# A change to a kernel

A Trainium2 kernel in Tile for eight cores. Each change is traced through the code before it is run; then its result is given, and at the end why.

## The inputs

From the reference program:

~~~python
kernel_name = 'mk_audio_tower_d1_tok_audfeat512_r4_7a1646'
~~~

The reference program's inputs, by name, type and shape, before any split over the cores:

~~~text
x: bfloat16 [16, 750, 64]
L0_tok_kernel: bfloat16 [9, 64, 128]
L0_tok_bias: bfloat16 [128]
L0_attn_Wqkv: bfloat16 [128, 384]
L0_attn_bqkv: bfloat16 [384]
L0_attn_Wout: bfloat16 [128, 128]
L0_attn_bout: bfloat16 [128]
L0_attn_ln_gamma: bfloat16 [128]
L0_attn_ln_beta: bfloat16 [128]
L0_attn_decay_logits: bfloat16 [8]
L0_ffn_W_router: bfloat16 [128, 32]
L0_ffn_b_router: bfloat16 [32]
L0_ffn_W_up: bfloat16 [8, 128, 341]
L0_ffn_b_up: bfloat16 [8, 341]
L0_ffn_W_down: bfloat16 [32, 341, 128]
L0_ffn_b_down: bfloat16 [32, 128]
~~~

## The kernel

This version passes the check below.

~~~python
import numpy as np
import concourse.bass as bass
import concourse.tile as tile
from concourse import mybir
from concourse.kernels.custom_comms import mesh
from concourse.libnrt import PhysicalAddress, get_dma_mask_from_physical, logical_to_physical_core_id
F32 = mybir.dt.float32
F16 = mybir.dt.float16
BF = mybir.dt.bfloat16
I32 = mybir.dt.int32
U32 = mybir.dt.uint32
ALU = mybir.AluOpType
ACT = mybir.ActivationFunctionType
AX = mybir.AxisListType
GROUPS = [list(range(8))]
NT = 12
TOPK = 371
NROW = 11872
RND = 7
EARLY = 4
NARM = 512
ORDER = (
    "1110540215412011004001242143214525041212410411013420420111032000210120201220222100302211110010120012"
    "0010223210312212031021103133001121133052123333330232300221030131301113333332031131322123303133332000"
    "231232020102210321313320223313200030332231322302003233233"
)
NA = (3, 3)
LAM_HALF = 1.0 / (1.0 + 1e-7)
FCH = ((0, 114), (114, 114), (228, 113))
def input_shard_spec():
    full = ("core_a", "core_b", "hbm")
    return {
        "x": (full, None, None),
        "L0_ffn_W_up": (full, None, None),
        "L0_ffn_b_up": (full, None),
        "L0_ffn_W_down": (full, None, None),
        "L0_ffn_b_down": (full, None),
    }
class InOrder:
    def __init__(self, tc, eng):
        self.tc, self.eng = tc, eng
    def __getattr__(self, name):
        f = getattr(self.eng, name)
        def call(*a, **k):
            return self.tc.keep_in_program_order(f(*a, **k))
        return call
def bcast_rows(ap, n):
    return ap.partition_broadcast(n)
def kernel(tc: tile.TileContext, ins: dict, outs: list) -> None:
    nc = tc.nc
    V, S, G, T, Y = nc.vector, nc.scalar, nc.gpsimd, nc.tensor, nc.sync
    out = outs[0]
    import ml_dtypes
    eye = np.eye(128, dtype=np.float32)
    pp = np.arange(128)
    band = np.zeros((128, 4, 128), np.float32)
    for t in range(128):
        for k in range(9):
            for b, off in ((0, 0), (1, 110)):
                r = t + k + off
                band[r % 128, 2 * b + r // 128 if r < 256 else 0, t] = 1.0
    band3 = np.zeros((128, 1, 128), np.float32)
    for t in range(128):
        for k in range(9):
            r = t + k + 110
            if r >= 256:
                band3[r - 256, 0, t] = 1.0
    for t in range(128):
        for k in range(9):
            r = t + k + 110
            if r >= 256:
                band[r % 128, 0, t] = 1.0 if (t <= r % 128 <= t + 8) else 0.0
    band = np.concatenate([band, band3], axis=1)
    cols = {}
    def pack(parts, dt):
        w = sum(v.shape[1] for v in parts.values())
        arr = np.zeros((128, w), np.float32)
        o = 0
        for k_, v in parts.items():
            arr[:, o : o + v.shape[1]] = v
            cols[k_] = (o, o + v.shape[1])
            o += v.shape[1]
        return arr.astype(dt)
    slot3 = np.arange(3)[None, :] * 128 + pp[:, None]
    ke = (pp // 16) % 4
    kk = pp // 64
    offs_np = np.concatenate(
        [(2 * np.arange(4)[None, :] + kk[:, None] + 1) * 8.0 ** -(r_ + 1) for r_ in range(RND)], axis=1
    )
    one = np.ones((128, 1))
    hm = (pp[:, None] // 16 == np.arange(8)[None, :]).astype(np.float32)
    cf32 = pack(
        {
            "eye32": eye,
            "pcol": pp[:, None],
            "vm1": np.where(pp[:, None] >= 102, -1.0, 0.0),
            "islot1": slot3 + 1,
            "junkrow": NROW + slot3,
            "offs": np.concatenate([offs_np, one * 8.0 ** -(np.arange(RND)[None, :] + 1)], axis=1),
            "ubsel": 1.0001 * (kk[:, None] == 0) * (pp[:, None] % 16 == 2) * (ke[:, None] == ke[None, :]),
            "esel": (ke[:, None] == np.arange(4)[None, :]) * (pp[:, None] % 16 == 0) * (kk[:, None] == 0),
            "parity": (pp[:, None] // 16 % 2 == np.arange(2)[None, :]),
            "blkm32": np.repeat(hm, 17, axis=1),
            "cutc": one * (TOPK - 0.5 - np.array([[0] * 4 + [1024] * 8])),
        },
        np.float32,
    )
    carry_np = np.ones((1, 4, 96))
    carry_np[:, :, 0] = 0
    cf16 = pack(
        {
            "eye16": eye,
            "causal": pp[:, None] <= pp[None, :],
            "su16": pp[:, None] < pp[None, :],
            "iota384": one * np.arange(384)[None, :],
            "iota_c": one * (1 + np.arange(96)[None, :]),
            "zero96": np.zeros((128, 96)),
        },
        np.float16,
    )
    same = ke[:, None] == ke[None, :]
    cbf = pack(
        {
            "sel0": same * (kk[:, None] == 0),
            "sel1": same * (kk[:, None] == 1),
            "nsel0": -0.5 * same * (kk[:, None] == 0),
            "nsel1": -0.5 * same * (kk[:, None] == 1),
            "negm": np.where(pp[:, None] <= pp[None, :], 0.0, -1e30),
        },
        ml_dtypes.bfloat16,
    )
    band_d = nc.inline_tensor(band.reshape(128, 640).astype(ml_dtypes.bfloat16), name="band_d")
    cf32_d = nc.inline_tensor(cf32, name="cf32_d")
    cf16_d = nc.inline_tensor(cf16, name="cf16_d")
    eyeb_d = nc.inline_tensor(eye.astype(ml_dtypes.bfloat16), name="eyeb_d")
    cbf_d = nc.inline_tensor(cbf, name="cbf_d")
    tab_d = nc.dram_tensor("tab_d", [1 + 128 * 96, 128], F16)
    ytab_d = nc.dram_tensor("ytab_d", [NROW + 384, 128], BF)
    h2_d = nc.dram_tensor("h2_d", [1484, 128], F16)
    import contextlib
    with contextlib.ExitStack() as es:
        es.enter_context(nc.allow_low_precision(reason="counts below 256 are exact in bfloat16"))
        cp = es.enter_context(tc.sbuf_pool(name="consts", bufs=1))
        wk = es.enter_context(tc.sbuf_pool(name="work", bufs=2))
        C32 = cp.tile([128, cf32.shape[1]], F32, name="C32")
        C16 = cp.tile([128, cf16.shape[1]], F16, name="C16")
        CB = cp.tile([128, cbf.shape[1]], BF, name="CB")
        def cst(t, k_):
            return t[:, cols[k_][0] : cols[k_][1]]
        eye16, causal, su16, iota384, iota_c, zero96 = (
            cst(C16, k_) for k_ in ("eye16", "causal", "su16", "iota384", "iota_c", "zero96")
        )
        sel0, sel1, nsel0, nsel1, negm = (cst(CB, k_) for k_ in ("sel0", "sel1", "nsel0", "nsel1", "negm"))
        eye32, pcol, vm1, islot1, junkrow, offs, ubsel, esel, parity, blkm32, cutc = (
            cst(C32, k_)
            for k_ in ("eye32", "pcol", "vm1", "islot1", "junkrow", "offs", "ubsel", "esel", "parity", "blkm32", "cutc")
        )
        with tc.psum_pool(name="psum1", bufs=8) as pp1:
            def ps(shape, dt=F32):
                return pp1.tile(shape, dt, name="ps", tag="ps")
            def bc_mid(ap, n):
                return ap.unsqueeze(1).to_broadcast([ap.shape[0], n, ap.shape[1]])
            def bc_last(ap, n):
                return ap.unsqueeze(len(ap.shape)).to_broadcast(list(ap.shape) + [n])
            x = ins["x"]
            x2 = cp.tile([128, 12, 128], BF, name="x2")
            V.memset(x2[64:128, 11, :], 0.0)
            xt = x[:, :, :].flatten().tensor
            eyeb = cp.tile([128, 128], BF, name="eyeb")
            Y.dma_start(out=x2[:, 0:6, :], in_=bass.AP(xt, 0, [[64, 128], [8192, 6], [1, 128]]))
            Y.dma_start(out=eyeb[:], in_=eyeb_d[:, :])
            Y.dma_start(out=x2[:, 6:11, :], in_=bass.AP(xt, 6 * 8192, [[64, 128], [8192, 5], [1, 128]]))
            Y.dma_start(out=x2[0:91, 11, :], in_=bass.AP(xt, 11 * 8192, [[64, 91], [1, 128]]))
            Y.dma_start(out=x2[91:92, 11, 0:64], in_=bass.AP(xt, 1499 * 64, [[64, 1], [1, 64]]))
            Wc = cp.tile([128, 5, 128], BF, name="Wc")
            kf = ins["L0_tok_kernel"][:, :, :].rearrange("k c f -> (k c) f")
            V.memset(Wc[64:128, 4, :], 0.0)
            lgb = cp.tile([128, 1], BF, name="lgb")
            bandt = cp.tile([128, 5, 128], BF, name="bandt")
            Y.dma_start(out=bandt[:].rearrange("p a b -> p (a b)"), in_=band_d[:, :])
            Y.dma_start(out=Wc[:, 0:4, :], in_=kf[0:512].rearrange("(j p) f -> p j f", p=128))
            Y.dma_start(out=Wc[0:64, 4, :], in_=kf[512:576])
            G.dma_start(out=lgb[:], in_=bass.AP(ins["L0_attn_decay_logits"][:].tensor, 0, [[1, 8], [0, 16], [1, 1]]))
            btok = cp.tile([128, 128], BF, name="btok")
            G.dma_start(out=btok[:], in_=bcast_rows(ins["L0_tok_bias"][:], 128))
            Y.dma_start(out=C16[:], in_=cf16_d[:, :])
            Wqkv = cp.tile([128, 384], BF, name="Wqkv")
            Y.dma_start(out=Wqkv[:], in_=ins["L0_attn_Wqkv"][:, :])
            brow = cp.tile([2, 384], BF, name="brow")
            V.memset(brow[:, 0:256], 1.0)
            V.memset(brow[:, 256:384], 0.0)
            G.dma_start(out=brow[0:1, :], in_=ins["L0_attn_bqkv"][:].unsqueeze(0))
            one1 = cp.tile([128, 1], F32, name="one1")
            V.memset(one1[:], 1.0)
            neg1 = cp.tile([128, 1], F32, name="neg1")
            V.memset(neg1[:], -1.0)
            inv128 = cp.tile([128, 128], BF, name="inv128")
            V.memset(inv128[:], 1.0 / 128)
            ninv = cp.tile([2, 128], BF, name="ninv")
            V.memset(ninv[:], -1.0 / 128)
            Wz = cp.tile([128, 384], F16, name="Wz")
            Y.dma_start(out=C32[:], in_=cf32_d[:, :])
            Y.dma_start(out=CB[:], in_=cbf_d[:, :])
            Wob = cp.tile([128, 128], BF, name="Wob")
            Y.dma_start(out=Wob[:], in_=ins["L0_attn_Wout"][:, :])
            bob = cp.tile([1, 128], BF, name="bob")
            Y.dma_start(out=bob[:], in_=ins["L0_attn_bout"][:].unsqueeze(0))
            gam = cp.tile([128, 128], BF, name="gam")
            bet = cp.tile([128, 128], BF, name="bet")
            Y.dma_start(out=gam[:], in_=bcast_rows(ins["L0_attn_ln_gamma"][:], 128))
            Y.dma_start(out=bet[:], in_=bcast_rows(ins["L0_attn_ln_beta"][:], 128))
            Wr = cp.tile([128, 32], BF, name="Wr")
            Y.dma_start(out=Wr[:], in_=ins["L0_ffn_W_router"][:, :])
            brz = cp.tile([128, 32], BF, name="brz")
            V.memset(brz[:], 0.0)
            Y.dma_start(out=brz[0:1, :], in_=ins["L0_ffn_b_router"][:].unsqueeze(0))
            onesb = cp.tile([128, 128], BF, name="onesb")
            V.memset(onesb[:], 1.0)
            ones16 = cp.tile([128, 128], F16, name="ones16")
            V.memset(ones16[:], 1.0)
            ones128 = cp.tile([128, 128], F32, name="ones128")
            G.memset(ones128[:], 1.0)
            half = cp.tile([128, 12], F32, name="half")
            nhalf = cp.tile([128, 3], F32, name="nhalf")
            V.memset(half[:], 0.5)
            V.memset(nhalf[:], -0.5)
            bup16 = cp.tile([114, 3], BF, name="bup16")
            V.memset(bup16[:], 0.0)
            zero = cp.tile([128, 1532], BF, name="zero")
            V.memset(zero[:], 0.0)
            aT = cp.tile([114, 4, 3, 384], F16, name="aT")
            V.memset(aT[:, :, 2, :], 1.0)
            bout = cp.tile([128, 128], F16, name="bout")
            V.memset(bout[:], 0.0)
            rs2 = cp.tile([128, 2, 13], BF, name="rs2")
            V.memset(rs2[:, :, 12:13], 0.0)
            vx = cp.tile([128, NT, 8, 17], F16, name="vx")
            G.memset(vx[:, :, :, 16], 1.0 / 64)
            V, S, G, T = (InOrder(tc, e) for e in (V, S, G, T))
            lam = cp.tile([128, 1], F32, name="lam")
            iexp = cp.tile([128, 9], F32, name="iexp")
            pw = cp.tile([128, 9], F32, name="pw")
            qk32 = cp.tile([128, 2, 128], F32, name="qk32")
            qd = cp.tile([128, 128], F16, name="qd")
            kdp = cp.tile([128, 2, 128], F16, name="kdp")
            l128 = pw[:, 8:9]
            Wout = cp.tile([128, 128], F16, name="Wout")
            Wog = cp.tile([128, 128], F16, name="Wog")
            bog = cp.tile([128, 128], F16, name="bog")
            for n, v in enumerate((-63.0, 1.0, 2.0, 4.0, 8.0, 16.0, 32.0, 64.0, 128.0)):
                nc.vector.memset(iexp[:, n : n + 1], v)
            def s_prep(g, d):
                S.activation(lam[:], lgb[:], ACT.Exp, scale=-1.0)
                V.tensor_scalar(lam[:], lam[:], 1.0, None, ALU.add)
                V.reciprocal(lam[:], lam[:])
                yield
                G.tensor_tensor(pw[:], lam[:].to_broadcast([128, 9]), iexp[:], op=ALU.pow)
                yield
                V.tensor_copy(qk32[:, 0, 0:1], pw[:, 0:1])
                for n in range(7):
                    yield
                    w = 1 << n
                    V.tensor_scalar(qk32[:, 0, w : 2 * w], qk32[:, 0, 0:w], pw[:, 1 + n : 2 + n], None, ALU.mult)
                yield
                S.copy(qd[:], qk32[:, 0, :])
                V.reciprocal(qk32[:, 1, :], qk32[:, 0, :])
                for a in range(2):
                    V.tensor_scalar(kdp[:, a, :], qk32[:, 1, :], parity[:, a : a + 1], None, ALU.mult)
            def s_wz(g, d):
                p = ps([128, 384])
                T.matmul(p[:], inv128[:], Wqkv[:], start=True, stop=False)
                T.matmul(p[:], ninv[:], brow[:], start=False, stop=True)
                yield
                V.tensor_tensor(Wz[:], Wqkv[:], p[:], ALU.subtract)
            def s_wout(g, d):
                for src, dst, n in ((Wob, Wout, 128), (bob, bout, 1)):
                    m = wk.tile([n, 1], F32, name="wmean")
                    j = wk.tile([n, 128], F16, name="wjunk")
                    S.activation(j[:], src[:], ACT.Copy, scale=-1.0 / 128, accum_out=m[:])
                    yield
                    S.activation(dst[0:n, :], src[:], ACT.Identity, bias=m[:])
                G.tensor_tensor(Wog[:], Wout[:], gam[:], op=ALU.mult)
                G.tensor_tensor(bog[:], bout[:], gam[:], op=ALU.mult)
            xsq = cp.tile([128, 12, 64], BF, name="xsq")
            rsq = cp.tile([128, 12], F32, name="rsq")
            for a in range(2):
                sl = slice(6 * a, 6 * a + 6)
                V.tensor_tensor(xsq[:, sl, :], x2[:, sl, 0:64], x2[:, sl, 0:64], ALU.mult)
                V.tensor_reduce(rsq[:, sl], xsq[:, sl, :], AX.X, ALU.add)
            V.tensor_copy(rs2[:, 0, 0:12], rsq[:])
            V.tensor_tensor(rs2[:, 1, 0:12], rsq[:], rs2[:, 0, 0:12], ALU.subtract)
            x2T = cp.tile([128, 1536], BF, name="x2T")
            for hh in range(2):
                p = ps([128, 768], BF)
                for j in range(6):
                    T.transpose(p[:, 128 * j : 128 * j + 128], x2[:, 6 * hh + j, :], eyeb[:])
                S.copy(x2T[:, 768 * hh : 768 * hh + 768], p[:])
            wps = ps([128, 12])
            for o0, cuts in ((0, ((0, 0), (1, 1))), (6, ((2, 5), (3, 6), (4, 7)))):
                seq = [(w, c, u) for w, c in cuts for u in range(2)]
                for n, (w, c, u) in enumerate(seq):
                    T.matmul(wps[:, o0 : o0 + 6], bandt[:, w, :], rs2[:, u, c : c + 6], start=n == 0, stop=n == len(seq) - 1)
            wsq = cp.tile([128, 12], F32, name="wsq")
            V.tensor_scalar(wsq[:], wps[:], 0.0, None, ALU.max)
            scl = cp.tile([128, 12], F32, name="scl")
            GT = ((0, 3), (6, 9), (3, 6), (9, 12))
            L = {}
            def late():
                Wup = cp.tile([128, 341], BF, name="Wup")
                Y.dma_start(out=Wup[:], in_=ins["L0_ffn_W_up"][0, :, :])
                bup = cp.tile([114, 3], F32, name="bup")
                for j, (f0, fn) in enumerate(FCH):
                    Y.dma_start(out=bup16[0:fn, j : j + 1], in_=ins["L0_ffn_b_up"][0, f0 : f0 + fn].unsqueeze(1))
                Wd = cp.tile([114, 3, 4, 128], BF, name="Wd")
                for j, (f0, fn) in enumerate(FCH):
                    Y.dma_start(out=Wd[0:fn, j, :, :], in_=ins["L0_ffn_W_down"][:, f0 : f0 + fn, :].rearrange("e f h -> f e h"))
                Y.dma_start(out=Wd[113:114, 2, :, :], in_=ins["L0_ffn_b_down"][:, :].unsqueeze(0))
                Y.dma_start(out=ytab_d[:, :].flatten().rearrange("(p q e) -> p q e", p=128, q=8), in_=zero[:].unsqueeze(1).to_broadcast([128, 8, 1532]))
                Y.dma_start(out=tab_d[0:1, :], in_=C16[0:1, 0:128])
                L["allo"] = []
                for k, n in enumerate((256, 324, 324, 324, 256)):
                    t = cp.tile([128, 8, n], BF, name="allo_%d" % k)
                    L["allo"].append(t)
                L.update(Wup=Wup, bup=bup, Wd=Wd, aT=aT)
            h = cp.tile([128, NT, 128], F16, name="h")
            z = cp.tile([128, NT, 128], F16, name="z")
            zT = cp.tile([128, NT, 128], F16, name="zT")
            qT = cp.tile([128, NT, 128], F16, name="qT")
            kT = cp.tile([128, 2, NT, 128], F16, name="kT")
            ktok = cp.tile([128, NT, 128], F16, name="ktok")
            A = cp.tile([128, NT, 136], F16, name="A")
            o16 = cp.tile([128, NT, 128], F16, name="o16")
            hb = cp.tile([128, NT, 128], F16, name="hb")
            h2 = cp.tile([128, NT, 128], F16, name="h2")
            xf = cp.tile([128, NT, 128], F16, name="xf")
            Pg = cp.tile([128, 32, NT], F32, name="Pg")
            st = [dict() for _ in GT]
            def stats(g, d, src, name):
                mv = d["mv"] = wk.tile([128, 3, 2], F32, name=name, bufs=4)
                b6 = wk.tile([128, 3, 6], F32, name="b6", bufs=8)
                for i in range(3):
                    V.bn_stats(b6[:, i, :], src[:, GT[g][0] + i, :])
                yield
                for i in range(3):
                    V.bn_aggr(mv[:, i, :], b6[:, i, :])
                yield
                d["r"] = rstd(mv[:, :, 1])
            def rstd(var):
                r = wk.tile([128, 3], F32, name="rstd", bufs=8)
                G.tensor_scalar(r[:], var, 1e-5, None, ALU.add)
                G.tensor_tensor(r[:], r[:], nhalf[:], op=ALU.pow)
                return r
            def s_conv(g, d):
                p = d["p"] = ps([128, 3, 128])
                for i in range(3):
                    t = GT[g][0] + i
                    o = 750 * (t // 6) + 128 * (t % 6)
                    for j in range(5):
                        T.matmul(p[:, i, :], x2T[:, o + 2 * j : o + 2 * j + 128], Wc[:, j, :], start=(j == 0), stop=(j == 4))
            def s_scl(g, d):
                t0, t1 = GT[g]
                if g != 3:
                    if g == 2:
                        t1 = 12
                        ws, sc, hf = (t[:].rearrange("p (a b) -> p a b", a=4)[:, 1:4:2, :] for t in (wsq, scl, half))
                    else:
                        ws, sc, hf = (t[:, t0:t1] for t in (wsq, scl, half))
                    G.tensor_tensor(sc, ws, hf, op=ALU.pow)
                    yield
                    V.tensor_scalar(sc, sc, 1e-7, None, ALU.add)
                    V.reciprocal(sc, sc)
                    V.tensor_scalar(sc, sc, 1.0, LAM_HALF, ALU.min, ALU.mult)
            def s_tanh(g, d):
                for i in range(3):
                    t = GT[g][0] + i
                    S.activation(h[:, t, :], d["p"][:, i, :], ACT.Tanh, scale=scl[:, t : t + 1])
            def s_relu(g, d):
                hs = h[:, GT[g][0] : GT[g][1], :]
                V.tensor_tensor(hs, hs, bc_mid(btok[:], 3), ALU.add)
                V.tensor_scalar(hs, hs, 0.0, None, ALU.max)
                yield
                yield from stats(g, d, h, "mv1")
            def s_z(g, d):
                for i in range(3):
                    t = GT[g][0] + i
                    V.tensor_scalar(z[:, t, :], h[:, t, :], d["mv"][:, i, 0:1], d["r"][:, i : i + 1], ALU.subtract, ALU.mult)
            def tr3(g, src, dst, bias=None):
                p = ps([128, 3, 128], F16)
                for i in range(3):
                    T.transpose(p[:, i, :], src[:, GT[g][0] + i, :], eye16)
                yield
                if bias is None:
                    S.copy(dst, p[:])
                else:
                    S.activation(dst, p[:], ACT.Identity, bias=bias)
            def s_zt(g, d):
                yield from tr3(g, z, zT[:, GT[g][0] : GT[g][1], :], one1[:])
            def s_qkv(g, d):
                sl = slice(*GT[g])
                d["pqk"] = []
                for w in range(2):
                    p = ps([128, 3, 128])
                    T.matmul(p[:], Wz[:, 128 * w : 128 * w + 128], zT[:, sl, :], start=True, stop=True)
                    d["pqk"].append(p)
                    yield
                p = d["pv"] = ps([128, 3, 128])
                for i in range(3):
                    T.matmul(p[:, i, :], zT[:, GT[g][0] + i, :], Wz[:, 256:384], start=True, stop=True)
            def s_elu(g, d):
                sl = slice(*GT[g])
                u = {}
                for w in (1, 0):
                    e = wk.tile([128, 3, 128], F16, name="e", bufs=8)
                    u[w] = e
                    S.activation(e[:], d["pqk"][w][:], ACT.Exp, bias=neg1[:])
                    yield
                    V.scalar_tensor_tensor(u[w][:], e[:], 1.0, d["pqk"][w][:], ALU.min, ALU.max)
                    yield
                    if w == 0:
                        V.tensor_tensor(qT[:, sl, :], u[w][:], bc_mid(qd[:], 3), ALU.mult)
                    else:
                        G.tensor_tensor(kT[:, 1, sl, :], u[w][:], bc_mid(kdp[:, 1, :], 3), op=ALU.mult)
                        V.tensor_tensor(kT[:, 0, sl, :], u[w][:], bc_mid(kdp[:, 0, :], 3), ALU.mult)
                    yield
                S.activation(vx[:, sl, :, 0:16], d["pv"][:].rearrange("p i (h e) -> p i h e", h=8), ACT.Copy, scale=1.0 / 64)
            def s_ktok(g, d):
                p = ps([128, 3, 128])
                for i in range(3):
                    t = GT[g][0] + i
                    for a in range(2):
                        T.matmul(p[:, i, :], kT[:, a, t, :], eye16, start=(a == 0), stop=(a == 1))
                yield
                S.copy(ktok[:, GT[g][0] : GT[g][1], :], p[:])
            def s_state(g, d):
                sl = slice(*GT[g])
                G.tensor_tensor(hb[:, sl, :], h[:, sl, :], bc_mid(bet[:], 3), op=ALU.add)
                yield
                for t in range(*GT[g]):
                    if t % 6 == 5:
                        continue
                    p = ps([128, 136])
                    if t % 6:
                        T.matmul(p[:], eye16, A[:, t, :], start=True, stop=False)
                    T.matmul(p[:], ktok[:, t, :], vx[:, t, :, :].rearrange("p h e -> p (h e)"), start=not t % 6, stop=True)
                    yield
                    V.scalar_tensor_tensor(A[:, t + 1, :], p[:], l128, blkm32, ALU.mult, ALU.mult)
            def s_score(a):
                def f(g, d):
                    sT = d["sT%d" % a] = wk.tile([128, 4, 3, 128], F16, name="sT", bufs=8)
                    pq = [ps([128, 3, 128]) for _ in range(4)]
                    for q in range(4):
                        if q < NA[a]:
                            T.matmul(pq[q][:], eyeb[:], bc_mid(negm, 3), start=True, stop=False)
                    for i in range(3):
                        t = GT[g][0] + i
                        for q in range(4):
                            r = slice(32 * q, 32 * q + 32)
                            T.matmul(pq[q][:, i, :], kT[r, a, t, :], qT[r, t, :], start=q >= NA[a], stop=q >= NA[a] or i == 2)
                    yield
                    for q in range(4):
                        if q in (1, 2, 3):
                            yield
                        if q < NA[a]:
                            S.activation(sT[:, q, :, :], pq[q][:], ACT.Relu)
                        else:
                            V.tensor_tensor(sT[:, q, :, :], pq[q][:], bc_mid(causal, 3), ALU.mult)
                return f
            def s_out(g, d):
                po = d["po"] = ps([128, 3, 8, 17])
                for i in range(3):
                    t = GT[g][0] + i
                    for hh in range(8):
                        sT = d["sT%d" % (hh % 2)]
                        if t % 6:
                            T.matmul(po[:, i, hh, :], qT[:, t, :], A[:, t, 17 * hh : 17 * hh + 17], start=True, stop=False)
                        T.matmul(po[:, i, hh, :], sT[:, hh // 2, i, :], vx[:, t, hh, :], start=not t % 6, stop=True)
                    yield
            def s_norm(g, d):
                po = d["po"]
                den = wk.tile([128, 3, 8], F32, name="den", bufs=4)
                V.tensor_scalar(den[:], po[:, :, :, 16], 1e-5 * 4 / 64, None, ALU.add)
                V.reciprocal(den[:], den[:])
                V.tensor_tensor(
                    o16[:, GT[g][0] : GT[g][1], :].rearrange("p i (h e) -> p i h e", h=8), po[:, :, :, 0:16], bc_last(den[:], 16), ALU.mult
                )
            def s_proj(g, d):
                oT = wk.tile([128, 3, 128], F16, name="oT", bufs=4)
                yield from tr3(g, o16, oT[:])
                yield
                for key, w, b in (("pp", Wout, bout), ("pg", Wog, bog)):
                    p = d[key] = ps([128, 3, 128])
                    T.matmul(p[:], ones16[:], bc_mid(b[:], 3), start=True, stop=False)
                    for i in range(3):
                        T.matmul(p[:, i, :], oT[:, i, :], w[:], start=False, stop=(i == 2))
                    yield
            def s_ln2(g, d):
                var = wk.tile([128, 3], F32, name="var2", bufs=4)
                for i in range(3):
                    j = wk.tile([128, 128], F16, name="sqj", bufs=4)
                    S.activation(j[:], d["pp"][:, i, :], ACT.Square, scale=128.0**-0.5, accum_out=var[:, i : i + 1])
                yield
                d["r"] = rstd(var[:])
            def s_h2(g, d):
                sl = slice(*GT[g])
                for i in range(3):
                    t = GT[g][0] + i
                    V.scalar_tensor_tensor(h2[:, t, :], d["pg"][:, i, :], d["r"][:, i : i + 1], hb[:, t, :], ALU.mult, ALU.add)
                yield
                yield from stats(g, d, h2, "mv3")
                b, c = divmod(GT[g][0], 6)
                hv_ = h2_d[742 * b + 128 * c : 742 * b + 742]
                n = 2 if c else 3
                Y.dma_start(out=hv_[0 : 128 * n].rearrange("(c p) f -> p c f", p=128), in_=h2[:, GT[g][0] : GT[g][0] + n, :])
                if c:
                    Y.dma_start(out=hv_[256:358], in_=h2[0:102, GT[g][0] + 2, :])
            def s_xf(g, d):
                for i in range(3):
                    t = GT[g][0] + i
                    V.tensor_scalar(xf[:, t, :], h2[:, t, :], d["mv"][:, i, 0:1], d["r"][:, i : i + 1], ALU.subtract, ALU.mult)
            def s_router(g, d):
                xfT = wk.tile([128, 3, 128], F16, name="xfT", bufs=4)
                yield from tr3(g, xf, xfT[:])
                yield
                p = d["pl"] = ps([128, 3, 32])
                T.matmul(p[:], onesb[:], bc_mid(brz[:], 3), start=True, stop=False)
                for i in range(3):
                    T.matmul(p[:, i, :], xfT[:, i, :], Wr[:], start=False, stop=(i == 2))
            def s_soft(g, d):
                lg = wk.tile([128, 3, 32], F32, name="lg", bufs=4)
                mx = wk.tile([128, 3], F32, name="mx", bufs=4)
                V.tensor_reduce(mx[:], d["pl"][:], AX.X, ALU.max)
                V.tensor_tensor(lg[:], d["pl"][:], bc_last(mx[:], 32), ALU.subtract)
                yield
                S.activation(lg[:], lg[:], ACT.Exp)
                d["lg"], d["mx"] = lg, mx
            def s_prob(g, d):
                lg, mx = d["lg"], d["mx"]
                V.tensor_reduce(mx[:], lg[:], AX.X, ALU.add)
                V.reciprocal(mx[:], mx[:])
                V.tensor_tensor(Pg[:, :, GT[g][0] : GT[g][1]].rearrange("p g i -> p i g"), lg[:], bc_last(mx[:], 32), ALU.mult)
                if g >= 2:
                    i = GT[g][1] - 1
                    V.tensor_scalar(Pg[96:128, :, i], Pg[96:128, :, i], vm1[96:128, :], None, ALU.add)
            stages = [s_scl, s_conv, s_tanh, s_relu, s_z, s_zt, s_qkv, s_elu, s_ktok, s_score(0), s_state, s_score(1),
                      s_out, s_norm, s_proj, s_ln2, s_h2, s_xf, s_router, s_soft, s_prob]
            V, S, G, T = nc.vector, nc.scalar, nc.gpsimd, nc.tensor
            late()
            def chain(fs, g, d):
                for f in fs:
                    r = f(g, d)
                    if r is not None:
                        yield from r
                    yield
            streams = [chain(stages, g, st[g]) for g in range(4)]
            streams += [chain([s_prep], 0, {}), chain([s_wz, s_wout], 0, {})]
            V, S, G, T = (InOrder(tc, e) for e in (V, S, G, T))
            for c in ORDER:
                next(streams[int(c)], None)
            S.copy(L["bup"][:], bup16[:])
            V, S, G, T = nc.vector, nc.scalar, nc.gpsimd, nc.tensor
            h2f = cp.tile([128, 1484], F16, name="h2f")
            Y.dma_start(out=h2f[:], in_=h2_d[:, :].flatten().rearrange("(p e) -> p e", p=128))
        pp_ = es.enter_context(tc.psum_pool(name="psum", bufs=5))
        pp2 = es.enter_context(tc.psum_pool(name="psum2", bufs=3))
        def ps(shape, dt=F32):
            return pp_.tile(shape, dt, name="ps", tag="ps")
        allo = L["allo"]
        Wup, bup, Wd, aT = L["Wup"], L["bup"], L["Wd"], L["aT"]
        PT = cp.tile([128, 8, 4, NT], F32, name="PT")
        mesh.tile_mesh_alltoall_device(
            tc,
            PT[:].rearrange("p r e i -> p r (e i)"),
            Pg[:].rearrange("p g i -> p (g i)"),
            "R p (S f) -> S p R f",
            replica_groups=GROUPS,
            stream="x",
        )
        mesh.tile_mesh_allgather_device(
            tc,
            tab_d[1 : 1 + 128 * 96, :].rearrange("(p r i) f -> p r (i f)", p=128, r=8),
            xf[:].rearrange("p i f -> p (i f)"),
            "R p f -> S p R f",
            replica_groups=GROUPS,
            stream="x",
        )
        PE_ = cp.tile([128, 4, 8, NT], F32, name="PE_")
        CC = cp.tile([128, 2, 4, 16], F32, name="CC")
        rest = cp.tile([128, 4, 96], F32, name="rest")
        V.tensor_copy(PE_[:].rearrange("p e r i -> p r e i"), PT[:])
        PEv = PE_[:].rearrange("p e r i -> p e (r i)")
        for e in range(4):
            V.max(out=CC[:, 0, e, 0:8], in_=PEv[:, e, :])
        for e in range(4):
            V.match_replace(out=rest[:, e, :], in_to_replace=CC[:, 0, e, 0:8], in_values=PEv[:, e, :], imm_value=-1.0)
        for e in range(4):
            V.max(out=CC[:, 0, e, 8:16], in_=rest[:, e, :])
        V.tensor_copy(CC[:, 1, :, :], CC[:, 0, :, :])
        pE = ps([128, 128])
        T.transpose(pE[:], CC[:].rearrange("p k e j -> p (k e j)"), eye32)
        ET = cp.tile([128, 128], F32, name="ET")
        S.copy(ET[:], pE[:])
        ub = wk.tile([128, 1], F32, name="ub")
        V.tensor_reduce(ub[:], ET[:], AX.X, ALU.max)
        pu = ps([128, 1])
        T.matmul(pu[:], ubsel, ub[:], start=True, stop=True)
        ub2 = wk.tile([128, 1], F32, name="ub2")
        V.tensor_copy(ub2[:], pu[:])
        sof = cp.tile([128, 5 * RND], F32, name="sof")
        V.tensor_scalar(sof[:], offs, ub2[:], None, ALU.mult)
        cut = {}
        cut["base"] = wk.tile([128, 1], F32, name="base")
        V.memset(cut["base"][:], 0.0)
        cut["thr"] = sof[:, 0:4]
        def narrow(rd, nv=2):
            base, thr = cut["base"], cut["thr"]
            cnt = wk.tile([128, 2], BF, name="cnt")
            sgn = wk.tile([128, 4], BF, name="sgn")
            for q in range(4):
                junk = wk.tile([128, 128], BF, name="junk", bufs=4)
                if q >= nv:
                    S.activation(junk[:], ET[:], ACT.Sign, bias=thr[:, q : q + 1], scale=-1.0, accum_out=sgn[:, q : q + 1])
                else:
                    V.tensor_scalar(junk[:], ET[:], thr[:, q : q + 1], None, ALU.is_ge, ALU.add, accum_out=cnt[:, q : q + 1])
            p = ps([128, 8])
            if nv:
                T.matmul(p[:, 0:nv], sel0, cnt[:], start=True, stop=True)
                T.matmul(p[:, nv : 2 * nv], sel1, cnt[:], start=True, stop=True)
            T.matmul(p[:, 2 * nv : 4 + nv], nsel0, sgn[:, nv:4], start=True, stop=True)
            T.matmul(p[:, 4 + nv : 8], nsel1, sgn[:, nv:4], start=True, stop=True)
            need = cutc[:, 4 - 2 * nv : 12 - 2 * nv]
            if rd < RND - 1:
                ob = wk.tile([128, 4], F32, name="ob")
                V.tensor_scalar(ob[:], sof[:, 4 * rd + 4 : 4 * rd + 8], base[:], None, ALU.add)
            acc = wk.tile([128, 1], F32, name="acc")
            j8 = wk.tile([128, 8], F32, name="j8")
            step = sof[:, 4 * RND + rd : 4 * RND + rd + 1]
            V.scalar_tensor_tensor(j8[:], p[:], 0.0, need, ALU.add, ALU.is_ge, accum_out=acc[:])
            if rd < RND - 1:
                t = wk.tile([128, 4], F32, name="thr")
                V.scalar_tensor_tensor(t[:], acc[:].to_broadcast([128, 4]), step, ob[:], ALU.mult, ALU.add)
                cut["thr"] = t[:]
            base2 = wk.tile([128, 1], F32, name="base")
            V.scalar_tensor_tensor(base2[:], acc[:], step, base[:], ALU.mult, ALU.add)
            cut["base"], cut["sgn"] = base2, sgn
        def per_expert(name):
            be = wk.tile([128, 4], F32, name="be")
            V.tensor_scalar(be[:], esel, cut["base"][:], None, ALU.mult)
            pth = ps([128, 4])
            T.matmul(pth[:], ones128[:], be[:], start=True, stop=True)
            th = cp.tile([128, 4], F32, name=name)
            V.tensor_copy(th[:], pth[:])
            return th
        for rd in range(EARLY):
            narrow(rd)
        th4 = per_expert("th4")
        sel = cp.tile([128, 4, 96], F16, name="sel")
        cum = cp.tile([128, 4, 96], F16, name="cum")
        end = cp.tile([128, 4], F32, name="end")
        fld = cp.tile([128, 4, 98], F16, name="fld")
        fldw = cp.tile([128, 4, 96], F16, name="fldw")
        V.tensor_copy(fld[:, :, 97], pcol.to_broadcast([128, 4]))
        c3 = cp.tile([128, 4, 3], F32, name="c3")
        w3 = cp.tile([128, 4, 3], F32, name="w3")
        p3 = cp.tile([128, 4, 3], F32, name="p3")
        gidx = cp.tile([128, 4, 3], U32, name="gidx")
        yidx = cp.tile([128, 4, 3], U32, name="yidx")
        Xg = cp.tile([128, 4, 3, 128], F16, name="Xg")
        eo = cp.tile([128, 4, 3, 128], BF, name="eo")
        hold = {}
        def pick(e):
            V.tensor_scalar(sel[:, e, :], PEv[:, e, :], th4[:, e : e + 1], None, ALU.is_ge)
            V.tensor_tensor_scan(cum[:, e, :], sel[:, e, :], zero96, 0.0, ALU.add, ALU.add)
            pof = ps([128, 1])
            T.matmul(pof[:], su16, cum[:, e, 95:96], start=True, stop=True)
            V.tensor_tensor(fld[:, e, 0:96], cum[:, e, :], sel[:, e, :], ALU.mult)
            V.tensor_copy(fld[:, e, 96:97], pof[:])
            V.tensor_tensor(end[:, e : e + 1], pof[:], cum[:, e, 95:96], ALU.add)
            oh0 = wk.tile([128, 384], F16, name="oh0")
            V.tensor_scalar(oh0[:], iota384, fld[:, e, 96:97], None, ALU.is_ge)
            oh = wk.tile([128, 384], F16, name="oh", bufs=4)
            V.scalar_tensor_tensor(oh[:], iota384, end[:, e : e + 1], oh0[:], ALU.is_lt, ALU.mult)
            pr = pp2.tile([128, 3, 98], F32, name="pr", tag="pr")
            for j in range(3):
                T.matmul(pr[:, j, :], oh[:, 128 * j : 128 * j + 128], fld[:, e, :], start=True, stop=True)
            js = wk.tile([128, 3], F32, name="js")
            V.scalar_tensor_tensor(js[:], islot1, 0.0, pr[:, :, 96], ALU.add, ALU.subtract)
            mc = wk.tile([128, 3, 96], F16, name="mc", bufs=4)
            for j in range(3):
                V.scalar_tensor_tensor(
                    mc[:, j, :], pr[:, j, 0:96], js[:, j : j + 1], iota_c, ALU.is_equal, ALU.mult, accum_out=c3[:, e, j : j + 1]
                )
            V.scalar_tensor_tensor(gidx[:, e, :], pr[:, :, 97], 96.0, c3[:, e, :], ALU.mult, ALU.add)
            V.tensor_copy(p3[:, e, :], pr[:, :, 97])
            hold[e] = (oh, mc)
        def gather(e):
            for j in range(3):
                tc.keep_in_program_order(
                    G.indirect_dma_start(
                        out=Xg[:, e, j, :],
                        out_offset=None,
                        in_=tab_d[:, :],
                        in_offset=bass.IndirectOffsetOnAxis(ap=gidx[:, e, j : j + 1], axis=0),
                    )
                )
        def weigh(e):
            oh, mc = hold[e]
            V.scalar_tensor_tensor(fldw[:, e, :], PEv[:, e, :], hold["th"][:, e : e + 1], PEv[:, e, :], ALU.is_ge, ALU.mult)
            pr = pp2.tile([128, 3, 96], F32, name="prw", tag="pr")
            for j in range(3):
                T.matmul(pr[:, j, :], oh[:, 128 * j : 128 * j + 128], fldw[:, e, :], start=True, stop=True)
            for j in range(3):
                mw = wk.tile([128, 96], F16, name="mw")
                V.scalar_tensor_tensor(
                    mw[:], mc[:, j, :], 0.0, pr[:, j, :], ALU.is_gt, ALU.mult, accum_out=w3[:, e, j : j + 1]
                )
            qi = wk.tile([128, 3], I32, name="qi")
            qf = wk.tile([128, 3], F32, name="qf")
            yx = wk.tile([128, 3], F32, name="yx")
            V.tensor_scalar(qi[:], c3[:, e, :], -3.5, 1.0 / 6, ALU.add, ALU.mult)
            V.scalar_tensor_tensor(yx[:], c3[:, e, :], 128.0, p3[:, e, :], ALU.mult, ALU.add)
            V.tensor_copy(qf[:], qi[:])
            V.scalar_tensor_tensor(yx[:], qf[:], -26.0, yx[:], ALU.mult, ALU.add)
            V.scalar_tensor_tensor(yx[:], yx[:], -128.0, junkrow, ALU.add, ALU.subtract)
            kx = wk.tile([128, 3], F32, name="kx")
            V.scalar_tensor_tensor(kx[:], w3[:, e, :], 0.0, yx[:], ALU.is_gt, ALU.mult)
            V.tensor_tensor(yidx[:, e, :], kx[:], junkrow, ALU.add)
        scattered = [[] for _ in range(4)]
        acc_of = {}
        xg_of = {}
        def load(e, i):
            pt = ps([128, 128], F16)
            T.transpose(pt[:], Xg[:, e, i, :], eye16)
            xgT = wk.tile([128, 128], F16, name="xgT", bufs=4)
            S.copy(xgT[:], pt[:])
            xg_of[e, i] = xgT
        def up(e, i):
            xgT = xg_of[e, i]
            p = acc_of[e, i] = ps([128, 4, 128])
            for j, (f0, fn) in enumerate(FCH):
                T.matmul(p[0:fn, j, :], Wup[:, f0 : f0 + fn], xgT[:], start=True, stop=True)
            for j, (f0, fn) in enumerate(FCH):
                S.activation(aT[0:fn, e, j, 128 * i : 128 * i + 128], p[0:fn, j, :], ACT.Silu, bias=bup[0:fn, j : j + 1])
        def down(e, i):
            p = acc_of[e, i]
            for j in range(3):
                T.matmul(p[:, 3, :], aT[:, e, j, 128 * i : 128 * i + 128], Wd[:, j, e, :], start=(j == 0), stop=(j == 2))
            S.activation(eo[:, e, i, :], p[:, 3, :], ACT.Copy, scale=w3[:, e, i : i + 1])
            d = tc.keep_in_program_order(
                G.indirect_dma_start(
                    out=ytab_d[:, :],
                    out_offset=bass.IndirectOffsetOnAxis(ap=yidx[:, e, i : i + 1], axis=0),
                    in_=eo[:, e, i, :],
                    in_offset=None,
                    compute_op=ALU.add,
                )
            )
            for o in scattered[e]:
                tc.declare_no_dep(d.ins, o.ins, reason="rows of one expert are distinct")
            scattered[e].append(d)
        pick(0)
        gather(0)
        narrow(4, 0)
        pick(1)
        gather(1)
        narrow(5, 0)
        pick(2)
        narrow(6, 0)
        S.activation(cut["sgn"][:, 0:1], cut["sgn"][:, 1:2], ACT.Silu)
        hold["th"] = per_expert("thf")
        weigh(0)
        weigh(1)
        S = InOrder(tc, S)
        tiles = [(e, i) for e in range(4) for i in range(3)]
        NTL = len(tiles)
        for n in range(NTL + 2):
            if n < NTL:
                load(*tiles[n])
            if 0 <= n - 1 < NTL:
                up(*tiles[n - 1])
            if n >= 2:
                down(*tiles[n - 2])
            if n == 1:
                pick(3)
            if n == 4:
                gather(2)
                weigh(2)
            if n == 7:
                gather(3)
                weigh(3)
        S = nc.scalar
        pieces = ((0, 256), (256, 324), (580, 324), (904, 324), (1228, 256))
        NP = len(pieces)
        ysrc = ytab_d[0:NROW].flatten().rearrange("(s p e) -> p s e", s=8, p=128)
        yr = [cp.tile([128, 8, an], BF, name="yr%d" % k) for k, (a0, an) in enumerate(pieces)]
        fin = [cp.tile([128, an], BF, name="fin%d" % k) for k, (a0, an) in enumerate(pieces)]
        of = out[:, :, :].flatten().rearrange("(r p e) -> p r e", r=8, p=128)
        with tc.collective(replica_groups=GROUPS, shared_outs=[t[:] for t in yr + allo], sems=2 * NP + 1) as cc:
            def spread(k):
                a0, an = pieces[k]
                inc = cc.remote_dma_broadcast_einops(
                    yr[k][:],
                    ysrc[:, :, a0 : a0 + an],
                    remote_sem=cc.sems[k],
                    rearrange="R p S e -> S p R e",
                    local_sem=cc.sems[2 * NP],
                )
                cc.wait_inc(cc.sems[k], inc, acquire=[yr[k][:]])
            def fold(k):
                a0, an = pieces[k]
                pair = wk.tile([128, 2, 512], F16, name="pair")
                V.tensor_tensor(pair[:, :, 0:an], yr[k][:, 4:6, :], yr[k][:, 6:8, :], ALU.add)
                p = ps([128, 512])
                T.matmul(p[:, 0:an], eye16, h2f[:, a0 : a0 + an], start=True, stop=False)
                for r in range(4):
                    T.matmul(p[:, 0:an], eyeb[:], yr[k][:, r, :], start=False, stop=False)
                for r in range(2):
                    T.matmul(p[:, 0:an], eye16, pair[:, r, 0:an], start=False, stop=(r == 1))
                hn = an // 2
                S.copy(fin[k][:, 0:hn], p[:, 0:hn])
                V.tensor_copy(fin[k][:, hn:an], p[:, hn:an])
            def collect(k):
                a0, an = pieces[k]
                for arm in tc.SwitchCoreId([mybir.EngineType.Pool, mybir.EngineType.SP], n=NARM):
                    chip = arm.logical - arm.logical % 8
                    root = logical_to_physical_core_id(chip, arm.node_id_4)
                    pa = PhysicalAddress.from_phys(root)
                    rank = arm.logical % 8
                    cc.remote_dma(
                        allo[k][:, rank, :],
                        fin[k][:],
                        remote_sem=cc.sems[NP + k],
                        pid=pa.pnc,
                        routing_id=pa.rid,
                        dma_engine_mask=get_dma_mask_from_physical(arm.pa.phys, root),
                    )
                    if rank == 0:
                        inc = sum(
                            bin(get_dma_mask_from_physical(logical_to_physical_core_id(chip + r, arm.node_id_4), root)).count("1")
                            for r in range(8)
                        )
                        cc.wait_inc(cc.sems[NP + k], inc, acquire=[allo[k][:]])
                        Y.dma_start(out=of[:, :, a0 : a0 + an], in_=allo[k][:])
            for k in range(3):
                spread(k)
            for k in range(NP):
                fold(k)
                collect(k)
                if k + 3 < NP:
                    spread(k + 3)
            cc.wait_inc(
                cc.sems[2 * NP],
                NP * nc.gpsimd.remote_dma_broadcast_local_sem_inc,
                acquire_for_writing=[ytab_d[0:NROW]],
                block_collective=True,
            )
~~~

## The check

Each version is built for the chip and then run in the instruction-level simulator with its race detector on. The run must end, and the outputs must be finite and agree with the reference within bounds. A version can fail by a data race, a semaphore race, a deadlock, NaN or inf, wrong values, a read of memory that it has not written, or a refusal by the build. The simulator fills memory that was never written with NaN and refuses most reads of bytes that still belong to an earlier tile. Tile gives a tile its slot at its first write; tiles of one tag take their slots in the order in which the code first writes them, while other ready work may be reordered; a deadlock over slots is found when the kernel is built.

## Change 1, to the kernel above

~~~diff
--- before.py
+++ after.py
@@ -623,8 +623,8 @@
                     V.tensor_scalar(junk[:], ET[:], thr[:, q : q + 1], None, ALU.is_ge, ALU.add, accum_out=cnt[:, q : q + 1])
             p = ps([128, 8])
             if nv:
-                T.matmul(p[:, 0:nv], sel0, cnt[:], start=True, stop=True)
-                T.matmul(p[:, nv : 2 * nv], sel1, cnt[:], start=True, stop=True)
+                T.matmul(p[:, 0:nv], sel0, cnt[:, 0:nv], start=True, stop=True)
+                T.matmul(p[:, nv : 2 * nv], sel1, cnt[:, 0:nv], start=True, stop=True)
             T.matmul(p[:, 2 * nv : 4 + nv], nsel0, sgn[:, nv:4], start=True, stop=True)
             T.matmul(p[:, 4 + nv : 8], nsel1, sgn[:, nv:4], start=True, stop=True)
             need = cutc[:, 4 - 2 * nv : 12 - 2 * nv]
@@ -759,13 +759,13 @@
             scattered[e].append(d)
         pick(0)
         gather(0)
-        narrow(4, 0)
+        narrow(4, 2)
         pick(1)
         gather(1)
-        narrow(5, 0)
+        narrow(5, 2)
         pick(2)
-        narrow(6, 0)
-        S.activation(cut["sgn"][:, 0:1], cut["sgn"][:, 1:2], ACT.Silu)
+        narrow(6, 2)
+        S.activation(cut["sgn"][:, 2:3], cut["sgn"][:, 3:4], ACT.Silu)
         hold["th"] = per_expert("thf")
         weigh(0)
         weigh(1)
~~~

### Trace

1. The hunks in diff order.
 - Hunk 1: in `narrow`, the two count matmuls read `cnt[:, 0:nv]` instead of `cnt[:]`. They touch tag `cnt` (wk, two slots) and PSUM tile `p`, columns 0:nv and nv:2nv.
 - Hunk 2a: rounds 4, 5 and 6 go from nv=0 to nv=2. This touches `junk`, `cnt`, `sgn`, `p` and the `cutc` slice.
 - Hunk 2b: the `Silu` reads `sgn` column 3 and writes column 2, instead of column 1 into column 0.

2. Shapes in hunk 1. `cnt` is `[128, 2]` and nv takes only the value 2, by default in rounds 0 to 3 and explicitly in rounds 4 to 6. So `cnt[:, 0:2]` is the whole tile. Outputs `p[:, 0:2]` and `p[:, 2:4]` are two wide, like the operand. Rounds 0 to 3 therefore emit the same operands as before.

3. Are all eight columns of `p` written in round 4? The count matmuls fill 0:2 and 2:4. `p[:, 2 * nv : 4 + nv]` is 4:6 and `p[:, 4 + nv : 8]` is 6:8, both with `sgn[:, 2:4]`, two columns. That covers 0 to 7 once each. Four groups in one bank each have start=True. The Trainium skill's PSUM page says `first_mm` clears bits, not data, and each group is one matmul, so no partial sum is lost.

4. Is every operand written before its read? For q=0,1 the branch `q >= nv` is false, so V writes `cnt` columns 0 and 1. For q=2,3 ScalarE writes `sgn` columns 2 and 3. The matmuls read exactly `cnt` 0:2 and `sgn` 2:4. `sgn` columns 0:1 stay unwritten, so the old Silu source, column 1, would have been an unwritten read. The new line reads 3:4, written in round 6, and writes 2:3. That column's earlier readers are the two round-6 matmuls, through the same tile, so the overwrite is a tracked dependency. The Silu result has no later reader.

5. Does `need` match? `cutc` has twelve columns: four of 370.5, then eight of 370.5 − 1024 = −653.5. With nv=2 the slice is `cutc[:, 0:8]`: four of 370.5 over the raw counts and four of −653.5 over the sign columns. For an expert and kk, 16 partitions of `ET` times 128 entries give 2048 values. The sign sum is below − above, and times −0.5 it is above − 1024. Both halves test count ≥ 370.5.

6. Do the thresholds still cover 1 to 8? `offs` holds (2q + kk + 1)·8^-(r+1). Counts use q=0,1 for both kk through `sel0` and `sel1`; signs use q=2,3. That is steps 1 to 4 and 5 to 8. `accum_out=acc[:]` sums the passing ones, so column order is irrelevant. `sof[:, 4 * rd + 4 : 4 * rd + 8]` and `step` do not depend on nv. At round 6 the `rd < RND - 1` test is false and only `base2` is formed, as before.

7. Could mixing comparison and sign move the cut? They differ only where a value equals a threshold: `is_ge` counts it whole, sign counts it half. The later use, `weigh`, also compares with `is_ge`, so the counts for q=0,1 now agree more closely with it. The counts are at most 128 per partition, exact in BF, and `allow_low_precision` still encloses them. The cut remains valid.

8. Slots. In round 4, `cnt` takes the slot of round 2, whose readers are two T matmuls already behind `acc` of round 2; round 5 follows round 3, round 6 follows round 4. `junk` has four slots and four tiles a round, each with one writer and no reader: V for q=0,1 and S for q=2,3. `pick(0)` to `pick(2)` sit between on V, using tags `oh0`, `oh`, `js` and `mc`, and none of them waits on a later `junk` or `cnt`. No PSUM tile is added: each round still takes one of the five `ps` slots. A cycle would need an earlier tile held by a later one; only `oh` and `mc` are held through `weigh`, and their count (three by then, of four) is unchanged.

9. Engine legality. V reads fp32 SBUF `ET` with a `[128, 1]` scalar and writes BF SBUF; T reads BF `cnt` against BF `sel0`. These are the types of rounds 0 to 3. SBUF growth is nil, since the `cnt` tag already has its two slots from rounds 0 to 3.

10. Weighing. No fault was found. The riskiest new access is the partly written `sgn` of round 6; `cut["sgn"][:, 3:4]` closes it by reading a written column, and `need` follows nv for the values. The forecast is that the version passes.

Verdict before the run: it passes the check (chance of passing: 96 in 100).

### Result

The version passed the check.

## Why change 1 passed

A near version read memory that it had not written, or went out of bounds:

~~~text
concourse.bass_interp.WorkerFailure: Worker process crashed during simulation: 1 (exit code 1), 2 (exit code 1), 3 (exit code 1), 4 (exit code 1), 5 (exit code 1), 6 (exit code 1), 7 (exit code 1), 8 (exit code 1)
Worker 1 raised RuntimeError: Attempt to read data for sbuf tensor sgn_1562 (id: 260) accessed memory that's uninitialized
(The other workers' errors are in this exception's `raised`, and on stderr.)
~~~

From that version to this one:

~~~diff
--- before.py
+++ after.py
@@ -624,6 +624,6 @@
             p = ps([128, 8])
             if nv:
-                T.matmul(p[:, 0:nv], sel0, cnt[:], start=True, stop=True)
-                T.matmul(p[:, nv : 2 * nv], sel1, cnt[:], start=True, stop=True)
+                T.matmul(p[:, 0:nv], sel0, cnt[:, 0:nv], start=True, stop=True)
+                T.matmul(p[:, nv : 2 * nv], sel1, cnt[:, 0:nv], start=True, stop=True)
             T.matmul(p[:, 2 * nv : 4 + nv], nsel0, sgn[:, nv:4], start=True, stop=True)
             T.matmul(p[:, 4 + nv : 8], nsel1, sgn[:, nv:4], start=True, stop=True)
@@ -766,5 +766,5 @@
         pick(2)
         narrow(6, 2)
-        S.activation(cut["sgn"][:, 0:1], cut["sgn"][:, 1:2], ACT.Silu)
+        S.activation(cut["sgn"][:, 2:3], cut["sgn"][:, 3:4], ACT.Silu)
         hold["th"] = per_expert("thf")
         weigh(0)
~~~

The place most likely to break is the set of columns each `narrow` call leaves unwritten. With nv=2 the loop writes `cnt` columns 0 and 1 on the Vector engine and, through `if q >= nv`, only `sgn` columns 2 and 3 on the Scalar engine. `sgn` columns 0 and 1 are never written in any round that uses nv=2. The last reader, `S.activation(cut["sgn"][:, 2:3], cut["sgn"][:, 3:4], ACT.Silu)`, takes column 3, which round 6 wrote, and its target column 2 has no reader after the two sign matmuls.

The near version also ran rounds 4 to 6 with nv=2 but kept `cut["sgn"][:, 1:2]` as the source. Its message says that data of tensor `sgn_1562` was read while uninitialized, which is that column. The other differing lines, `cnt[:]` against `cnt[:, 0:nv]`, name the same two columns at nv=2 and change nothing. In the kernel before the change nv was 0 in round 6, so all four `sgn` columns were written and column 1 was safe.

The values hold because `need`, the slice `cutc[:, 0:8]`, pairs four thresholds of 370.5 with the counts and four of -653.5 with the sign sums. The deciding rule, that unwritten memory may as a rule not be read, comes from the check and the message.

On a chip. No chip run of this version is shown, and a pass in the simulator leaves that open.

The trace in hindsight. Step 4 decided it: it found `sgn` columns 0:1 unwritten and named the old Silu source as the read that would fail, which the near run confirms. The count in step 8, "three by then, of four", is right for the point it speaks of: only `pick(0)` to `pick(2)` come before `narrow(6, 2)`, `weigh(0)` and `weigh(1)`. `pick(3)` follows at n == 1 and makes the fourth `oh` and `mc` tile, for which `bufs=4` has a slot. The recount of 16 partitions by 128 entries, 2048 values and the offset 1024 stands. The run settles the doubt of step 7 over comparison against sign counting for these inputs, and the slot doubt of step 8.

To carry over. When a change moves columns of a shared tile from one engine's branch to another's, list which columns each call still writes and check every later reader, including a dummy activation placed after the loop.
